# A change to a kernel

A Trainium2 kernel in raw Bass. Each change is traced through the code before it is run; then its result is given, and at the end why.

## The inputs

From the reference program:

~~~python
kernel_name = 'mk_flamingo_gated_d1_seqx_r4_573a83'
~~~

The reference program's inputs, by name, type and shape:

~~~text
x: float32 [16, 128, 256]
ctx_1024: float32 [16, 128, 256]
g_xattn: float32 [1]
g_ffn: float32 [1]
L0_xattn_Wq: float32 [256, 256]
L0_xattn_bq: float32 [256]
L0_xattn_Wk: float32 [256, 256]
L0_xattn_bk: float32 [256]
L0_xattn_Wv: float32 [256, 256]
L0_xattn_bv: float32 [256]
L0_xattn_Wo: float32 [256, 256]
L0_xattn_bo: float32 [256]
L0_ffn_Wg: float32 [256, 16]
L0_ffn_W1: float32 [16, 256, 512]
L0_ffn_b1: float32 [16, 512]
L0_ffn_W11: float32 [16, 256, 512]
L0_ffn_b11: float32 [16, 512]
L0_ffn_W2: float32 [16, 512, 256]
L0_ffn_b2: float32 [16, 256]
L0_ffn_Ws1: float32 [256, 1024]
L0_ffn_bs1: float32 [1024]
L0_ffn_Ws11: float32 [256, 1024]
L0_ffn_bs11: float32 [1024]
L0_ffn_Ws2: float32 [1024, 256]
L0_ffn_bs2: float32 [256]
~~~

## The kernel

This version passes the check below. Parts that the changes do not touch are left out, as marked.

~~~python
from contextlib import ExitStack
import concourse.bass as bass
from concourse import mybir
P = 128
F32 = mybir.dt.float32
F32R = mybir.dt.float32r
I32 = mybir.dt.int32
U32 = mybir.dt.uint32
ALU = mybir.AluOpType
ACT = mybir.ActivationFunctionType
AX = mybir.AxisListType
TILES = 16
D = 256
DC = D // P
# ... lines 15 to 21 left out
E = 16
# ... lines 23 to 29 left out
PAIRS = TILES // 2
UNITS = 4
TOKENS = TILES * P
TOPK = 2
BLOCKS = (TOPK * TOKENS + E * (P - 1)) // P
# ... lines 35 to 38 left out
ITEMS = E + 2
USLOTS = 2
WSLOTS = 3
UCOLS = 2 * DC * HID
DCOLS = HC * D
BCOLS = 2 * HID + D
# ... lines 45 to 55 stand in the diff
C_IT = C_IB + BLOCKS
CONSTS = C_IT + TILES
B_Q, B_K, B_V, B_S1, B_S11 = 0, DC, 2 * DC, 3 * DC, 3 * DC + SC
BIASES = 3 * DC + 2 * SC
def flamingo_layer(nc, x, ctx_t, attn_w, col_bias, bo, g_xattn, g_ffn, w_gate, up_w, down_w, expert_bias,
                   bs2, consts, out):
    es = ExitStack()
    with es:
        def sb(name, shape, dt=F32):
            return es.enter_context(nc.sbuf_tensor(name, shape, dt))
        def sem(name):
            return es.enter_context(nc.semaphore(name))
# ... lines 68 to 70 left out
        mid = es.enter_context(nc.psum_tensor("mid", [P, 2, 512], F32))
# ... lines 72 to 74 left out
        const = sb("const", [P, CONSTS])
        ident = const[:, C_ID:C_ID + P]
# ... lines 77 to 81 left out
        xfT_hi = sb("xfT_hi", [P, DC, TOKENS], F32R)
# ... lines 83 to 86 left out
        dring = sb("dring", [P, WSLOTS, DCOLS])
        bring = sb("bring", [P, WSLOTS, BCOLS])
        xsT_hi = sb("xsT_hi", [P, 2, D], F32R)
        xsT_lo = sb("xsT_lo", [P, 2, D], F32R)
# ... lines 91 to 97 stand in the diff
        oh = sb("oh", [P, PAD + TILES, E])
        run = sb("run", [P, 2, PAD + TILES, E])
        pre = sb("pre", [P, 2, E // 2 + E])
        pos_f = sb("pos_f", [P, TOPK, TILES])
        pos = sb("pos", [P, TOPK, TILES], U32)
        gate = sb("gate", [P, TOPK, TILES])
# ... lines 104 to 106 left out
        blk_end = sb("blk_end", [P, E], I32)
# ... lines 108 to 110 left out
        def part(cols):
# ... lines 112 to 114 left out
        kblk = part(2 * RH * CTX).rearrange("p (s h k) -> p s h k", s=2, h=RH)
        probs = part(2 * HG * CTX).rearrange("p (s h k) -> p s h k", s=2, h=HG)
        pT = part(2 * 4 * P).rearrange("p (g h q) -> p g h q", g=2, h=4)
        wqkvo = part(4 * DC * D).rearrange("p (w c n) -> p w c n", w=4, c=DC)
        vpad = part(2 * UNITS * HG * CW).rearrange("p (s u h c) -> p s u h c", s=2, u=UNITS, h=HG)
        xn = part(2 * D).rearrange("p (b n) -> p b n", b=2)
        xnT = part(DC * 2 * P).rearrange("p (c n) -> p c n", c=DC)
        ctxT = part(DC * 2 * CTX).rearrange("p (c n) -> p c n", c=DC)
        ctxT_1 = part(DC * 2 * CTX).rearrange("p (c n) -> p c n", c=DC)
        qT = part(DC * 2 * P).rearrange("p (c n) -> p c n", c=DC)
        kT = part(DC * 2 * CTX).rearrange("p (c n) -> p c n", c=DC)
        outT = part(UNITS * P).rearrange("p (u q) -> p u q", u=UNITS)
        bo_bc = part(D)
        bo_g = part(D)
        taken[0] = 0
        gshT = part(2 * HC * 512).rearrange("p (s c n) -> p s c n", s=2, c=HC)
        sil = part(2 * 512).rearrange("p (s n) -> p s n", s=2)
        rt = part(4 * TILES * E).rearrange("p (i n) -> p i n", i=4)
        blk_cmp = part(BLOCKS * E).rearrange("p (b e) -> p b e", e=E)
        taken[0] -= (4 * TILES + BLOCKS) * E
        blocks_at = taken[0]
        hb1 = part(2 * HID).rearrange("p (s n) -> p s n", s=2)
        hb11 = part(2 * HID).rearrange("p (s n) -> p s n", s=2)
        gg = part(2 * HID).rearrange("p (s n) -> p s n", s=2)
        gT = part(2 * HID).rearrange("p (s c n) -> p s c n", s=2, c=HC)
        xs = part(XBUFS * D).rearrange("p (s n) -> p s n", s=XBUFS)
        ysb = part(2 * D).rearrange("p (s n) -> p s n", s=2)
        raw = part(2 * UCOLS).rearrange("p (s n) -> p s n", s=2)
# ... lines 143 to 145 left out
        last_bank = (last, work, mid[:, 0, :], mid[:, 1, :])
        raw_first = dring[:, 1:WSLOTS, :].rearrange("p s n -> p (s n)")
        yg_a = xf_all[:, :, :].rearrange("p (t k) n -> p t k n", k=TOPK)
        yg_b = arena[:, blocks_at:blocks_at + GATHERS * TOPK * D].rearrange("p (t k n) -> p t k n", t=GATHERS, k=TOPK)
        xfs = sb("xfs", [P, 2, D])
        xfT = sb("xfT", [P, DC, 2 * P])
# ... lines 152 to 155 left out
        ve1 = sb("ve1", [P, 2])
        ve2 = sb("ve2", [P, 2])
        rs1 = sb("rs1", [P, 2])
        rs2 = sb("rs2", [P, 2])
        mhalf = sb("mhalf", [P, 1])
# ... lines 161 to 171 left out
        xfT_ready = sem("xfT_ready")
# ... lines 173 to 186 left out
        raw_first_loaded = sem("raw_first_loaded")
# ... lines 188 to 197 left out
        xfT_hi_kept = sem("xfT_hi_kept")
# ... lines 199 to 207 left out
        ln1_var = sem("ln1_var")
        ln1_rstd = sem("ln1_rstd")
# ... lines 210 to 228 left out
        heads_copied = sem("heads_copied")
        o_ps = sem("o_ps")
        o_taken = sem("o_taken")
        xf_ready = sem("xf_ready")
# ... lines 233 to 238 stand in the diff
        rank_taken = sem("rank_taken")
        table_ready = sem("table_ready")
        pos_ready = sem("pos_ready")
        gate_exp_in = sem("gate_exp_in")
# ... lines 243 to 284 left out
        LAST = PAIRS - 1
        @block.sync
        def _(sp):
            sp.dma_start(x_all[:, 0:2, :], x[:, 0:2, :]).then_inc(x_head_loaded, 16)
            sp.dma_start(const[:, :], consts).then_inc(const_loaded, 16)
# ... lines 290 to 299 left out
            sp.dma_start(wg_pad[:, :, 0:E], w_gate).then_inc(wg_loaded, 16)
            def load_raw(i):
                sp.dma_start(raw[:, i % 2, :], up_w[i]).then_inc(raw_odd if i % 2 else raw_even, 16)
            def load_down(i):
                done = w_odd if i % 2 else w_even
                sp.dma_start(dring[:, i % WSLOTS, :], down_w[i]).then_inc(done, 16)
                if 0 < i <= E:
# ... lines 307 to 315 left out
            sp.dma_start(raw_first, up_w[0]).then_inc(raw_first_loaded, 16)
# ... lines 317 to 325 left out
            sp.dma_start(raw_first, up_w[1]).then_inc(raw_odd, 16)
# ... lines 327 to 334 left out
            sp.wait_ge(scattered, 16 * TILES * TOPK)
# ... lines 336 to 338 left out
            for i in range(3, ITEMS):
# ... lines 340 to 344 left out
                else:
                    end = sp.value_load(blk_end[0:1, bass.ds(i - WSLOTS - 1, 1)], min_val=1, max_val=BLOCKS)
                    sp.wait_ge(y_ready, end)
# ... lines 348 to 353 left out
        def _(pe):
            mm, tr = nc.tensor.matmul, nc.tensor.transpose
# ... lines 356 to 427 left out
            def router(j):
                pe.wait_ge(xfT_ready, j + 1)
# ... lines 430 to 434 left out
            def pair(j, slot, ahead, ahead2, behind):
                for u in range(UNITS):
                    if behind and u == 0:
                        pe.wait_ge(lg_taken, j - 1) if not isinstance(j, int) or j > 1 else pe.wait_ge(xnT_ready, j + 2)
                        project_out(j - 1, 0)
                    if u < 2:
                        scores(j, u + 2)
                    elif ahead:
                        scores(j + 1, u - 2)
                    if behind and u == 1:
                        pe.wait_ge(kT_ready, DC * j + 2 * DC) if ahead else pe.wait_ge(o_taken, 2 * j - 1)
                        project_out(j - 1, 1)
                    if not behind and u == 0:
                        pe.wait_ge(v_copied, j + 2)
                        project_xnT(j + 1)
                    if ahead and behind and u == 2:
                        pe.wait_ge(qT_ready, DC * j + 2 * DC)
                        project_v(j + 1)
                    if ahead2 and u == 3:
                        pe.wait_ge(xfT_ready, j) if behind else pe.wait_ge(qT_ready, DC * j + 2 * DC)
                        project_xnT(j + 2)
                    transpose_probs(j, u)
                    if ahead and u == 0:
                        pe.wait_ge(o_taken, 2 * j - 1) if behind else pe.wait_ge(xnT_ready, j + 2)
                        project_k(j + 1)
                    if ahead and u == 1:
                        pe.wait_ge(o_taken, 2 * j) if behind else pe.wait_ge(kT_ready, DC * j + 2 * DC)
                        project_q(j + 1)
                    if behind and u == 2:
                        pe.wait_ge(v_copied, j + 2) if ahead else pe.wait_ge(o_taken, 2 * j)
                        transpose_xf(j - 1)
                    if behind and u == 3:
                        if ahead2:
                            pe.wait_ge(xnT_ready, j + 3)
                        router(j - 1)
                    weigh_values(j, u, slot)
            pe.wait_ge(const_loaded, 16)
            project_xnT(0, mid[:, 0, :])
# ... lines 473 to 476 left out
            project_v(0, mid[:, 1, :])
# ... lines 478 to 483 left out
            pair(0, 0, True, True, False)
            pair(1, 1, True, True, True)
            with pe.Fori(1, LAST // 2) as i:
                for q in range(2):
                    pair(2 * i + q, q, True, True, True)
            pair(LAST - 1, 0, True, False, True)
            pair(LAST, 1, False, False, True)
            def shared_up(s, c, halves=range(2)):
# ... lines 492 to 496 left out
                x_hi = [xfT_hi[:, k, GROUP * P * g:GROUP * P * (g + 1)] for k in range(DC)]
                x_lo = [xfT_lo[:, k, GROUP * P * g:GROUP * P * (g + 1)] for k in range(DC)]
                for w in halves:
                    for k in range(DC):
                        o = (w * DC + k) * HID + c * P
                        w_hi, w_lo = u_hi[:, slot, o:o + P], u_lo[:, slot, o:o + P]
                        mm(big[:, c % 2, w, :], w_hi, x_hi[k], start=(k == 0), stop=False)
                        mm(big[:, c % 2, w, :], w_hi, x_lo[k], start=False, stop=False)
                        i = mm(big[:, c % 2, w, :], w_lo, x_hi[k], start=False, stop=(k == DC - 1))
# ... lines 506 to 510 left out
            def shared_down(s, tiles=range(GROUP)):
                slot = (ITEMS - 1) % WSLOTS if s >= TILES // GROUP else 0
                for t in tiles:
# ... lines 514 to 516 left out
                    for c in range(HC):
                        if t == 0:
                            pe.wait_ge(gsh_ready, HC * s + c + 1)
                        i = mm(zbank[t % 2][:, 0:D], gshT[:, s % 2, c, t * P:(t + 1) * P], dring[:, slot, c * D:(c + 1) * D],
                               start=(c == 0), stop=(c == HC - 1))
                    i.then_inc(z_ps, 1)
            pe.wait_ge(lg_taken, LAST)
            project_out(LAST, 0)
            project_out(LAST, 1, last)
# ... lines 526 to 529 left out
            pe.wait_ge(o_taken, 2 * LAST + 2)
            transpose_xf(LAST)
            shared_up(0, 1, [1])
            router(LAST)
# ... lines 534 to 542 stand in the diff
            shared_up(1, 1)
            shared_up(1, 2)
            shared_up(1, 3)
            pe.wait_ge(w_even, 32)
            shared_down(0)
            pe.wait_ge(xfT_kept, PAIRS)
# ... lines 549 to 552 left out
            def item_of(b):
                return pe.value_load(blk_item[0:1, bass.ds(b, 1)], min_val=1, max_val=E)
            def transpose_rows(b, q):
                pe.wait_ge(xs_loaded[q], 4 * (b - q) + 16)
                if not (isinstance(b, int) and b < 1):
# ... lines 558 to 561 left out
            def up(b, p):
# ... lines 563 to 568 left out
                if not (isinstance(b, int) and b < 2):
                    pe.wait_ge(h_taken, b - 1)
                for w in range(2):
                    for k in range(DC):
                        o = (w * DC + k) * HID
                        x_hi, x_lo = xsT_hi[:, p, k * P:(k + 1) * P], xsT_lo[:, p, k * P:(k + 1) * P]
                        mm(big[:, p, w, :], x_hi, u_hi[:, slot, o:o + HID], start=(k == 0), stop=False)
                        mm(big[:, p, w, :], x_hi, u_lo[:, slot, o:o + HID], start=False, stop=False)
                        i = mm(big[:, p, w, :], x_lo, u_hi[:, slot, o:o + HID], start=False, stop=(k == DC - 1))
                i.then_inc(up_ps, 1)
            def transpose_hidden(b, p):
                pe.wait_ge(g_ready, b + 1)
                if not (isinstance(b, int) and b < 1):
                    pe.wait_ge(gT_ready, b)
                for c in range(HC):
                    i = tr(mid[:, 0, c * P:(c + 1) * P], gg[:, p, c * P:(c + 1) * P], ident)
                i.then_inc(gt_ps, 1)
            def down(b, p):
                slot = pe.snap(item_of(b) % WSLOTS)
                pe.wait_ge(gT_ready, b + 1)
                if not (isinstance(b, int) and b < 1):
                    pe.wait_ge(y_ready, b)
                for c in range(HC):
                    i = mm(mid[:, 1, 0:D], gT[:, p, c, :], dring[:, slot, c * D:(c + 1) * D], start=(c == 0), stop=(c == HC - 1))
                i.then_inc(down_ps, 1)
            pe.wait_ge(table_ready, 1)
            pe.wait_ge(rank_taken, 1)
            pe.wait_ge(z_taken, 3 * GROUP)
            def slot(n, q, rows, ahead):
                p = q % 2
                if ahead:
# ... lines 600 to 617 left out
            with pe.Fori(1, LOOPED // 4) as i:
# ... lines 619 to 629 left out
            def last_down(n):
# ... lines 631 to 638 left out
                for t in range(GROUP):
# ... lines 640 to 643 left out
                    mm(last_bank[t][:, 0:D], g_hi, w_hi, start=(c == 0), stop=False)
                    mm(last_bank[t][:, 0:D], g_hi, w_lo, start=False, stop=False)
                    i = mm(last_bank[t][:, 0:D], g_lo, w_hi, start=False, stop=(c == HC - 1))
                    if c == HC - 1:
                        i.then_inc(z_ps, 1)
                    elif t == GROUP - 1:
# ... lines 650 to 656 left out
        def _(act):
# ... lines 658 to 661 left out
            def exps(j, u):
                n = 4 * j + u
                act.wait_ge(negmax_ready, n + 1)
                if not (isinstance(n, int) and n < 2):
# ... lines 666 to 670 left out
            def copy_probs(j, u):
                n = 4 * j + u
                if not (isinstance(n, int) and n < 1):
                    act.wait_ge(av_ready, n)
                for g in range(1 if isinstance(j, int) and j == LAST and u > 0 else 2):
                    act.wait_ge(pt_ready, 2 * n + g + 1)
                    nc.scalar.activation(pT[:, g, :, :].rearrange("p h q -> p (h q)"), mid[:, g, :], ACT.Copy) \
                        .then_inc(pt_copied, 1)
            def copy_heads(j, u):
                n = 4 * j + u
# ... lines 681 to 692 stand in the diff
                        exps(j + 1, u - 2)
                    copy_heads(j, u)
                    if u == 2 and ahead2:
                        load_context(j + 2)
# ... lines 697 to 707 stand in the diff
                nc.scalar.activation(u_hi[:, 1, part], raw_first[:, part], ACT.Copy).then_inc(next_hi, 1)
            def shared_silu(s, c):
                n = HC * s + c
                o = B_S1 + HC * (s // (TILES // GROUP)) + c
# ... lines 712 to 721 left out
            def silu(b, p):
                act.wait_ge(h1_ready, b + 1)
                if isinstance(b, int) and b < 1:
# ... lines 725 to 728 left out
            def copy_hidden(b, p):
                act.wait_ge(gt_ps, b + 1)
                if not (isinstance(b, int) and b < 2):
                    act.wait_ge(down_ps, b - 1)
                nc.scalar.activation(gT[:, p, :, :].rearrange("p c n -> p (c n)"), mid[:, 0, :], ACT.Copy).then_inc(gT_ready, 1)
            def load_rows(b, q):
                act.wait_ge(xs_ps, b - XBUFS + 1)
                act.dma_start(xs[:, q, :], sorted_x[bass.ds(b * P, P), :]).then_inc(xs_loaded[q], 16)
            def store_rows(b, p):
                act.wait_ge(y_ready, b + 1)
                act.dma_start(sorted_y[bass.ds(b * P, P), :], ysb[:, p, :]).then_inc(y_st_odd if p else y_st_even, 16)
            def slot(n, q, rows, store, ahead):
                if rows:
                    load_rows(n + AHEAD, (q + AHEAD) % XBUFS)
                if ahead:
# ... lines 744 to 747 left out
            act.wait_ge(scattered, 16 * TILES * TOPK)
# ... lines 749 to 756 left out
            with act.Fori(1, LOOPED // 4) as i:
# ... lines 758 to 761 left out
            def round_hidden(n):
# ... lines 763 to 766 left out
                nc.scalar.activation(gs_hi[:, n % 2, :], gshT[:, h % 2, c, :], ACT.Copy).then_inc(gs_hi_ready, 1)
# ... lines 768 to 778 left out
        def _(dve):
# ... lines 780 to 782 left out
            def link(ins):
                links[0] += 1
                ins.then_inc(dve_step, 1)
                dve.wait_ge(dve_step, base[0] + links[0])
            def carry():
                v.memset(carrier[:, :], 0.0)
            def norm_var(src, mv, ve, b, done):
# ... lines 790 to 793 left out
                v.tensor_scalar(ve[:, b:b + 1], mv[:, b, 1:2], EPS, None, ALU.add).then_inc(done, 1)
            def ln1_stats(j, b):
                norm_var(x_all[:, 2 * j + b, :], mv1, ve1, b, ln1_var)
            def ln1_apply(j, b):
                dve.wait_ge(ln1_rstd, 2 * j + b + 1)
                if not (isinstance(j, int) and j < 1):
                    dve.wait_ge(xnT_ps, j)
                v.tensor_scalar(xn[:, b, :], x_all[:, 2 * j + b, :], mv1[:, b, 0:1], rs1[:, b:b + 1],
                                ALU.subtract, ALU.mult).then_inc(xn_ready, 1)
            def add_attention(j, b, bank=work):
# ... lines 804 to 806 left out
                v.scalar_tensor_tensor(out=x_all[:, n, :], in0=bank[:, 0:D], scalar=tanh_g[:, 0:1], in1=x_all[:, n, :],
                                       op0=ALU.mult, op1=ALU.add).then_inc(o_taken, 1)
# ... lines 809 to 812 left out
            def ln2_apply(j, b):
                n = 2 * j + b
                dve.wait_ge(ln2_rstd, n + 1)
                if not (isinstance(j, int) and j < 1):
                    dve.wait_ge(xf_kept, 32 * j)
                v.tensor_scalar(xfs[:, b, :], x_all[:, n, :], mv2[:, b, 0:1], rs2[:, b:b + 1],
                                ALU.subtract, ALU.mult).then_inc(xf_ready, 1)
# ... lines 820 to 824 left out
            def row_inv(j, u):
                n = 4 * j + u
                dve.wait_ge(exps_done, n + 1)
                if not (isinstance(n, int) and n < 2):
                    dve.wait_ge(probs_ready, n - 1)
                v.reciprocal(rinv[:, u % 2, :], rsum[:, u % 2, :]).then_inc(rinv_ready, 1)
            def normalise_upper(j, u):
                dve.wait_ge(rinv_ready, 4 * j + u + 1)
                v.tensor_tensor(probs[:, u % 2, 4:HG, :], probs[:, u % 2, 4:HG, :],
                                rinv[:, u % 2, 4:HG].unsqueeze(2).to_broadcast([P, HG - 4, CTX]), ALU.mult).then_inc(upper_ready, 1)
            def copy_upper(j, u):
                n = 4 * j + u
                dve.wait_ge(av_ready, n)
                dve.wait_ge(pt_ready, 2 * n + 2)
                v.tensor_copy(pT[:, 1, :, :].rearrange("p h q -> p (h q)"), mid[:, 1, :]).then_inc(pt_copied, 1)
            def copy_xnT(j, bank=work):
                dve.wait_ge(xnT_ps, j + 1)
                if not (isinstance(j, int) and j < 1):
                    dve.wait_ge(q_ps, j)
                v.tensor_copy(xnT.rearrange("p c n -> p (c n)"), bank[:, :]).then_inc(xnT_ready, 1)
            def copy_k(j):
                dve.wait_ge(k_ps, j + 1)
                if not (isinstance(j, int) and j < 1):
                    dve.wait_ge(kblk_ready, 4 * j)
                for m in range(DC):
                    v.tensor_scalar(kT[:, m, :], work[:, m * 2 * P:(m + 1) * 2 * P], bias[:, B_K + m:B_K + m + 1], None, ALU.add) \
                        .then_inc(kT_ready, 1)
            def copy_q(j, bank=work):
                dve.wait_ge(q_ps, j + 1)
                if not (isinstance(j, int) and j < 1):
                    dve.wait_ge(scores_ready, 4 * j)
                for m in range(DC):
                    v.tensor_scalar(qT[:, m, :], bank[:, m * 2 * P:(m + 1) * 2 * P], bias[:, B_Q + m:B_Q + m + 1], SCALE,
                                    ALU.add, ALU.mult).then_inc(qT_ready, 1)
            def copy_v(j, slot, bank=work):
                dve.wait_ge(v_ps, j + 1)
                if not (isinstance(j, int) and j < 2):
# ... lines 862 to 864 left out
            def copy_xfT(j):
                dve.wait_ge(xfT_ps, j + 1)
                if not (isinstance(j, int) and j < 1):
                    dve.wait_ge(lg_ps, j)
                    dve.wait_ge(xfT_kept, j)
                v.tensor_copy(xfT[:, :, :].rearrange("p c n -> p (c n)"), work[:, :]).then_inc(xfT_ready, 1)
            def choose_copy(j):
                dve.wait_ge(lg_ps, j + 1)
                v.tensor_copy(logits[:, :, :], work[:, 0:2 * P].rearrange("p (b e) -> p b e", b=2)[:, :, 0:E]) \
# ... lines 874 to 879 stand in the diff
                link(ins)
# ... lines 881 to 905 stand in the diff
                return ins
            def last_slot(u):
                j = LAST
                if u < 2:
                    add_attention(j - 1, u)
                if u == 0:
                    row_max(j, 2)
# ... lines 913 to 924 stand in the diff
                    ln2_apply(j - 1, 1)
                if u == 2:
                    row_inv(j, 3)
                    normalise_upper(j, 3)
                    copy_xfT(j - 1)
# ... lines 930 to 932 left out
            def pair(j, slot, ahead, behind, ahead2):
                for u in range(UNITS):
                    final = isinstance(j, int) and j == LAST
                    if final:
                        last_slot(u)
                        continue
                    if behind and u < 2:
                        add_attention(j - 1, u)
                    if ahead2 and u == 3:
                        copy_xnT(j + 2)
                    if u < 2:
                        row_max(j, u + 2)
                    elif ahead:
                        row_max(j + 1, u - 2)
                    if u < UNITS - 1:
                        row_inv(j, u + 1)
                    elif ahead:
                        row_inv(j + 1, 0)
                    if not behind and u == 0:
                        copy_xnT(j + 1)
                    if behind and u < 2:
                        ln2_stats(j - 1, u)
                    if ahead2 and u == 0:
                        ln1_stats(j + 2, 0)
                    if ahead and u < 2:
                        (copy_k, copy_q)[u](j + 1)
                    if ahead2 and u == 1:
# ... lines 960 to 975 stand in the diff
            v.memset(oh[:, 0:PAD, :], 0.0)
            v.memset(run[:, :, 0:PAD, :], 0.0)
            v.memset(pre[:, :, :], 0.0)
            v.memset(mhalf[:, :], -0.5).then_inc(half_ready, 1)
# ... lines 980 to 986 left out
            copy_xnT(0, mid[:, 0, :])
# ... lines 988 to 994 left out
            copy_v(0, 0, mid[:, 1, :])
# ... lines 996 to 999 left out
            copy_v(1, 1)
            row_inv(0, 0)
            dve.wait_ge(x_loaded, 16)
            dve.wait_ge(tanh_ready, 1)
# ... lines 1004 to 1010 stand in the diff
                    pair(2 * i + q, q, True, True, True)
            assert links[0] - before == LINKS, links[0] - before
            base[0] = (LAST // 2 - 2) * LINKS
            pair(LAST - 1, 0, True, True, False)
            pair(LAST, 1, False, True, False)
            def copy_rows(b, p):
                dve.wait_ge(xs_ps, b + 1)
                if not (isinstance(b, int) and b < 2):
# ... lines 1019 to 1022 left out
            def shared_hidden(s, chunks):
                for c in chunks:
# ... lines 1025 to 1029 left out
                    v.scalar_tensor_tensor(out=gshT[:, s % 2, c, :], in0=big[:, c % 2, 1, :], scalar=bias[:, o:o + 1],
                                           in1=sil[:, c % 2, :], op0=ALU.add, op1=ALU.mult).then_inc(gsh_ready, 1)
            def add_shared(s, tiles=range(GROUP)):
                h, g = divmod(s, TILES // GROUP)
                for t in tiles:
# ... lines 1035 to 1038 left out
                        dve.wait_ge(combined, min(tile + 1, TILES - GROUP - 1) if g == 2 else tile + 1)
                    bank = last_bank[t] if h > 0 else zbank[t % 2]
                    v.scalar_tensor_tensor(out=x_all[:, tile, :], in0=bank[:, 0:D], scalar=tanh_g[:, 1:2],
                                           in1=x_all[:, tile, :], op0=ALU.mult, op1=ALU.add).then_inc(z_taken, 1)
                    dve.wait_ge(z_taken, n + 1)
# ... lines 1044 to 1058 stand in the diff
                return rt[:, i, :].rearrange("p (t e) -> p t e", t=TILES)
            ROUND = float(1 << 23)
            AT = E // 2
            dve.wait_ge(totals_ps, 1)
            link(v.tensor_scalar(cnt[:, 0, :], mid[:, 1, 0:E], P / 2 - 0.5, 1.0 / P, ALU.add, ALU.mult))
            link(v.tensor_scalar(cnt[:, 1, :], cnt[:, 0, :], ROUND, None, ALU.add))
            link(v.tensor_scalar(pre[:, 0, AT:], cnt[:, 1, :], -ROUND, 1.0, ALU.add, ALU.max))
            cur, step = 0, 1
            while step < E:
                link(v.tensor_tensor(pre[:, 1 - cur, AT:], pre[:, cur, AT:], pre[:, cur, AT - step:AT + E - step], ALU.add))
# ... lines 1069 to 1079 stand in the diff
            v.tensor_copy(pos[:, :, :], pos_f[:, :, :]).then_inc(pos_ready, 1)
            shared_hidden(1, [0])
            v.tensor_copy(blk_end[:, :], ends)
            link(v.tensor_tensor(blk_cmp[:, :, :], ends.unsqueeze(1).to_broadcast([P, BLOCKS, E]),
                                 const[:, C_IB:C_IB + BLOCKS].unsqueeze(2).to_broadcast([P, BLOCKS, E]), ALU.is_le))
            link(v.tensor_reduce(blk_f[:, :], blk_cmp[:, :, :], AX.X, ALU.add))
            v.tensor_scalar(blk_item[:, :], blk_f[:, :], float(E - 1), 1.0, ALU.min, ALU.add).then_inc(table_ready, 1)
            def next_lo(n):
                part = slice(n * UCOLS // NEXT_PIECES, (n + 1) * UCOLS // NEXT_PIECES)
                dve.wait_ge(next_hi, n + 1)
                return v.tensor_tensor(u_lo[:, 1, part], raw_first[:, part], u_hi[:, 1, part], ALU.subtract)
            next_lo(0)
            for n in range(1, NEXT_PIECES):
                shared_hidden(1, [n])
                ins = next_lo(n)
            ins.then_inc(split_done, 1)
# ... lines 1096 to 1105 left out
            link(v.tensor_scalar(gtmp[:, 2, :], gtmp[:, 1, :], 1.0, None, ALU.add))
            link(v.reciprocal(gtmp[:, 0, :], gtmp[:, 2, :]))
            link(v.tensor_scalar(gate[:, 0, :], gtmp[:, 0, :], tanh_g[:, 1:2], None, ALU.mult))
            v.tensor_tensor(gate[:, 1, :], gate[:, 0, :], gtmp[:, 1, :], ALU.mult).then_inc(gates_ready, 1)
            def slot_of(b):
                item = dve.value_load(blk_item[0:1, bass.ds(b, 1)], min_val=1, max_val=E)
                return dve.snap(item % WSLOTS)
            def add_biases(b, p):
                slot = slot_of(b)
                dve.wait_ge(up_ps, b + 1)
                if not (isinstance(b, int) and b < 2):
                    dve.wait_ge(s_ready, b - 1)
                    dve.wait_ge(g_ready, b - 1)
                v.tensor_tensor(hb1[:, p, :], big[:, p, 0, :], bring[:, slot, 0:HID], ALU.add).then_inc(h1_ready, 1)
                v.tensor_tensor(hb11[:, p, :], big[:, p, 1, :], bring[:, slot, HID:2 * HID], ALU.add).then_inc(h_taken, 1)
            def hidden(b, p):
                dve.wait_ge(s_ready, b + 1)
                dve.wait_ge(h_taken, b + 1)
                if not (isinstance(b, int) and b < 2):
                    dve.wait_ge(gt_ps, b - 1)
                v.tensor_tensor(gg[:, p, :], last[:, :], hb11[:, p, :], ALU.mult).then_inc(g_ready, 1)
            def add_out_bias(b, p):
                slot = slot_of(b)
                dve.wait_ge(down_ps, b + 1)
                if not (isinstance(b, int) and b < 2):
                    dve.wait_ge(y_st_odd if p else y_st_even, 8 * (b - p))
                v.tensor_tensor(ysb[:, p, :], mid[:, 1, 0:D], bring[:, slot, 2 * HID:BCOLS], ALU.add).then_inc(y_ready, 1)
            dve.wait_ge(table_ready, 1)
            def slot(n, q, rows, ahead):
                p = q % 2
                if ahead:
# ... lines 1137 to 1139 left out
                if ahead:
# ... lines 1141 to 1151 left out
            with dve.Fori(1, LOOPED // 4) as i:
# ... lines 1153 to 1164 left out
            def combine(t):
                n, yg = t % GATHERS, yg_b if t >= GATHERS else yg_a
                dve.wait_ge(gathered[t // GROUP], 32 * GROUP)
                link(v.scalar_tensor_tensor(out=x_all[:, t, :], in0=yg[:, n, 0, :], scalar=gate[:, 0, t:t + 1], in1=x_all[:, t, :],
                                            op0=ALU.mult, op1=ALU.add))
                v.scalar_tensor_tensor(out=x_all[:, t, :], in0=yg[:, n, 1, :], scalar=gate[:, 1, t:t + 1], in1=x_all[:, t, :],
                                       op0=ALU.mult, op1=ALU.add).then_inc(combined, 1)
# ... lines 1172 to 1190 left out
                    combine(TILES - 2)
                if h > 0 and c == 1 and n not in (9, 13):
                    add_shared(3 + h)
            add_shared(7)
# ... lines 1195 to 1205 stand in the diff
                    pool.wait_ge(xf_ready, 2 * j)
                g.tensor_tensor(rs2[:, b:b + 1], ve2[:, b:b + 1], mhalf[:, :], ALU.pow).then_inc(ln2_rstd, 1)
            def spread_keys(j, u):
                b, m = divmod(u, 2)
# ... lines 1210 to 1212 left out
                if not (isinstance(n, int) and n < 2):
                    pool.wait_ge(scores_ready, n - 1)
                g.tensor_tensor(kblk[:, u % 2, :, :],
                                kT[:, m, b * CTX:(b + 1) * CTX].unsqueeze(1).to_broadcast([P, RH, CTX]),
                                head_mask[:, :].unsqueeze(2).to_broadcast([P, RH, CTX]), ALU.mult) \
                    .then_inc(kblk_ready, 1)
            def bias_x(j):
                pool.wait_ge(xn_ready, 2 * j + 2)
                rows = x_all[:, bass.ds(2 * j, 2), :]
                g.tensor_tensor(rows, rows, bo_g.unsqueeze(1).to_broadcast([P, 2, D]), ALU.add).then_inc(x_biased, 1)
            def normalise(j, u):
                n = 4 * j + u
                pool.wait_ge(rinv_ready, n + 1)
                heads = 4 if isinstance(j, int) and j == LAST and u > 0 else HG
# ... lines 1227 to 1238 stand in the diff
                pool.wait_ge(hi_done, before + 1)
# ... lines 1240 to 1249 stand in the diff
                        normalise(j, u + 1)
                    elif ahead:
# ... lines 1252 to 1273 stand in the diff
            spread_keys(0, 0)
            spread_keys(0, 1)
            spread_keys(0, 2)
            pool.wait_ge(bo_loaded, 16)
            pool.wait_ge(tanh_ready, 1)
# ... lines 1279 to 1293 stand in the diff
            pool.wait_ge(zeroed, 16 * ZDMAS)
            for t in range(TILES):
                for k in range(TOPK):
                    g.indirect_dma_start(out=sorted_x, out_offset=bass.IndirectOffsetOnAxis(ap=pos[:, k, t:t + 1], axis=0),
                                         in_=xf_all[:, t, :], in_offset=None).then_inc(scattered, 16)
                if t % GROUP == GROUP - 1:
                    pool.wait_ge(scattered, 16 * TOPK * (t + 1))
# ... lines 1301 to 1303 left out
            split(PIECES, raw[:, 0, :], 0, 0, 1)
            pool.wait_ge(table_ready, 1)
            def split_expert(i, slot):
                pool.wait_ge(raw_odd if slot else raw_even, 8 * i + (8 if slot else 0))
                end = pool.value_load(blk_end[0:1, bass.ds(i - USLOTS - 1, 1)], min_val=1, max_val=BLOCKS)
                pool.wait_ge(up_ps, end)
                g.tensor_tensor(pool_mark[:, :], mhalf[:, :], mhalf[:, :], ALU.mult)
                split(PIECES + i - 2, raw[:, slot, :], slot, 0, 1)
            with pool.Fori(0, (E - 2) // 2) as i:
# ... lines 1313 to 1316 left out
            g.tensor_tensor(bs2_bc[:, :], bs2_bc[:, :], tanh_g[:, 1:2].to_broadcast([P, D]), ALU.mult).then_inc(bs2_ready, 1)
            pool.wait_ge(bs2_ready, 1)
            pool.wait_ge(z_taken, TILES)
            for t in range(0, TILES, GROUP):
                rows = x_all[:, t:t + GROUP, :]
                g.tensor_tensor(rows, rows, bs2_bc[:, :].unsqueeze(1).to_broadcast([P, GROUP, D]), ALU.add).then_inc(bs2_added, 1)
# ... lines 1323 to 1329 left out
            for t in range(TILES):
                yg = yg_b if t >= GATHERS else yg_a
                for k in range(TOPK):
                    g.indirect_dma_start(out=yg[:, t % GATHERS, k, :], out_offset=None, in_=sorted_y,
                                         in_offset=bass.IndirectOffsetOnAxis(ap=pos[:, k, t:t + 1], axis=0)) \
                        .then_inc(gathered[t // GROUP], 16)
                if t % GROUP == GROUP - 1:
                    pool.wait_ge(gathered[t // GROUP], 16 * TOPK * GROUP)
def kernel(x, ctx_1024, g_xattn, g_ffn, L0_xattn_Wq, L0_xattn_bq, L0_xattn_Wk, L0_xattn_bk, L0_xattn_Wv, L0_xattn_bv,
# ... lines 1339 to 1350 left out
    def expert_rows(w):
        w = np.asarray(w)
        return w.reshape(E, w.shape[1] // P, P, w.shape[2]).transpose(0, 2, 1, 3).reshape(E, P, -1)
    expert_up = np.concatenate([expert_rows(w) for w in (L0_ffn_W1, L0_ffn_W11)], axis=2)
    halves = [slice(h * HID, (h + 1) * HID) for h in range(HALVES)]
# ... lines 1356 to 1363 left out
    consts[:, C_TRI:C_TRI + P] = i[:, None] < i[None, :]
    consts[:, C_ONE:C_ONE + P] = 1
    consts[:, C_HM:C_HM + HG] = i[:, None] // DH == np.arange(HG)[None, :]
    consts[:, C_IE:C_IE + E] = np.arange(E)
    consts[:, C_IB:C_IB + BLOCKS] = np.arange(BLOCKS)
    consts[:, C_IT:C_IT + TILES] = np.arange(TILES) * P
    ins = {
        "x": np.asarray(x).transpose(1, 0, 2),
        "ctx_t": np.asarray(ctx_1024).reshape(PAIRS, 2 * CTX, DC, P).transpose(0, 3, 2, 1),
# ... lines 1373 to 1386 left out
~~~

## The check

Each version is built for the chip and then run in the instruction-level simulator with its race detector on. The run must end, and the outputs must be finite and agree with the reference within bounds. A version can fail by a data race, a semaphore race, a deadlock, NaN or inf, wrong values, a read of memory that it has not written, or a refusal by the build. The simulator fills memory that was never written with NaN and refuses most reads of bytes that still belong to an earlier tile.

## Change 1, to the kernel above

~~~diff
--- before.py
+++ after.py
@@ -45,11 +45,11 @@
 ZROWS = WSLOTS * DCOLS // D
 ZDMAS = -(-BLOCKS // ZROWS)
 GROUP = 4
-PIECES = UNITS * (PAIRS - 4)
+PIECES = 2 * (PAIRS - 4)
 GATHERS = 8
 NEXT_PIECES = 4
 PAD = TILES // 2
-EARLY = 2 * (PAIRS - 3)
+EARLY = 2 * (PAIRS - 1)
 C_ID, C_TRI, C_ONE, C_HM = 0, P, 2 * P, 3 * P
 C_IE = C_HM + HG
 C_IB = C_IE + E
@@ -91,7 +91,7 @@
         logits = sb("logits", [P, 2, E])
         top8 = sb("top8", [P, 2, 8])
         idx8 = sb("idx8", [P, 2, 8], U32)
-        idxf = sb("idxf", [P, TOPK, 2])
+        idxf = sb("idxf", [P, TOPK, TILES])
         chosen = sb("chosen", [P, TOPK, TILES, E])
         top2 = sb("top2", [P, TOPK, TILES])
         cnt = sb("cnt", [P, 2, E])
@@ -233,6 +233,8 @@
         xf_kept = sem("xf_kept")
         lg_ps = sem("lg_ps")
         lg_taken = sem("lg_taken")
+        choice_ready = sem("choice_ready")
+        choice_kept = sem("choice_kept")
         onehots_ready = sem("onehots_ready")
         rank_ps = sem("rank_ps")
         totals_ps = sem("totals_ps")
@@ -534,9 +536,7 @@
             shared_up(0, 2)
             pe.wait_ge(onehots_ready, 1)
             mm(mid[:, 1, 0:E], const[:, C_ONE:C_ONE + P], run[:, 0, PAD + TILES - 1, :], start=True, stop=True).then_inc(totals_ps, 1)
-            mm(mid[:, 0, 0:TILES * E], const[:, C_TRI:C_TRI + P], oh[:, PAD:, :].rearrange("p t e -> p (t e)"), start=True, stop=False)
-            mm(mid[:, 0, 0:TILES * E], const[:, C_ONE:C_ONE + P], run[:, 0, PAD - 1:PAD + TILES - 1, :].rearrange("p t e -> p (t e)"),
-               start=False, stop=True).then_inc(rank_ps, 1)
+            mm(mid[:, 0, 0:E], const[:, C_TRI:C_TRI + P], run[:, 0, PAD + TILES - 1, :], start=True, stop=True).then_inc(rank_ps, 1)
             shared_up(0, 3)
             pe.wait_ge(xfT_kept, 4)
             shared_up(1, 0)
@@ -681,12 +681,17 @@
                 act.wait_ge(av_ready, n + 1)
                 nc.scalar.activation(outT[:, u, :], last[:, 0:P], ACT.Identity, bias=bias[:, B_V + u % 2:B_V + u % 2 + 1]) \
                     .then_inc(heads_copied, 1)
+            def round_xfT(j):
+                act.wait_ge(xfT_ready, j + 1)
+                nc.scalar.activation(xfT_hi[:, :, bass.ds(2 * P * j, 2 * P)], xfT[:, :, :], ACT.Copy).then_inc(xfT_hi_kept, 1)
             def load_context(j):
                 act.wait_ge(v_ps, j)
                 act.dma_start(ctxT, ctx_t[j]).then_inc(ctx_loaded, 16)
-            def pair(j, ahead, ahead2):
+            def pair(j, ahead, ahead2, behind2):
                 for u in range(UNITS):
                     copy_probs(j, u)
+                    if behind2 and u == 0:
+                        round_xfT(j - 2)
                     if u < 2:
                         exps(j, u + 2)
                     elif ahead:
@@ -697,11 +702,12 @@
             act.wait_ge(bias_loaded, 16)
             exps(0, 0)
             exps(0, 1)
-            pair(0, True, True)
-            with act.Fori(1, LAST - 1) as j:
-                pair(j, True, True)
-            pair(LAST - 1, True, False)
-            pair(LAST, False, False)
+            pair(0, True, True, False)
+            pair(1, True, True, False)
+            with act.Fori(2, LAST - 1) as j:
+                pair(j, True, True, True)
+            pair(LAST - 1, True, False, True)
+            pair(LAST, False, False, True)
             act.wait_ge(raw_odd, 16)
             for n in range(NEXT_PIECES):
                 part = slice(n * UCOLS // NEXT_PIECES, (n + 1) * UCOLS // NEXT_PIECES)
@@ -874,6 +880,8 @@
                     .then_inc(lg_taken, 1)
             def choose(j):
                 dve.wait_ge(lg_taken, j + 1)
+                if not (isinstance(j, int) and j < 1):
+                    dve.wait_ge(choice_kept, j if not isinstance(j, int) else min(j, LAST - 1))
                 carry()
                 for b in range(2):
                     ins = v.max(top8[:, b, :], logits[:, b, :])
@@ -881,25 +889,26 @@
                 carry()
                 for b in range(2):
                     ins = v.max_index(idx8[:, b, :], top8[:, b, :], logits[:, b, :])
-                link(ins)
-                v.tensor_copy(top2[:, :, bass.ds(2 * j, 2)], top8[:, :, 0:TOPK].rearrange("p b k -> p k b"))
-                link(v.tensor_copy(idxf[:, :, :], idx8[:, :, 0:TOPK].rearrange("p b k -> p k b")))
-                link(v.tensor_tensor(chosen[:, :, bass.ds(2 * j, 2), :],
-                                     const[:, C_IE:C_IE + E].unsqueeze(1).unsqueeze(1).to_broadcast([P, TOPK, 2, E]),
-                                     idxf[:, :, :].unsqueeze(3).to_broadcast([P, TOPK, 2, E]), ALU.is_equal))
+                ins.then_inc(choice_ready, 1)
+            def take_choice(j):
+                dve.wait_ge(choice_ready, j + 1)
+                v.tensor_copy(top2[:, :, 2 * j:2 * j + 2], top8[:, :, 0:TOPK].rearrange("p b k -> p k b"))
+                link(v.tensor_copy(idxf[:, :, 2 * j:2 * j + 2], idx8[:, :, 0:TOPK].rearrange("p b k -> p k b")))
             def marks(first, end):
-                return v.tensor_tensor(oh[:, PAD + first:PAD + end, :], chosen[:, 0, first:end, :], chosen[:, 1, first:end, :], ALU.add)
+                link(v.tensor_tensor(chosen[:, :, first:end, :],
+                                     const[:, C_IE:C_IE + E].unsqueeze(1).unsqueeze(1).to_broadcast([P, TOPK, end - first, E]),
+                                     idxf[:, :, first:end].unsqueeze(3).to_broadcast([P, TOPK, end - first, E]), ALU.is_equal))
+                link(v.tensor_tensor(oh[:, PAD + first:PAD + end, :], chosen[:, 0, first:end, :], chosen[:, 1, first:end, :], ALU.add))
             def count_early():
-                link(marks(0, EARLY))
                 src, cur, step = oh, 1, 1
                 while step < EARLY:
                     link(v.tensor_tensor(run[:, cur, PAD:PAD + EARLY, :], src[:, PAD:PAD + EARLY, :],
                                          src[:, PAD - step:PAD + EARLY - step, :], ALU.add))
                     src, cur, step = run[:, cur], 1 - cur, 2 * step
                 assert cur == 1
-            def count(j):
-                link(marks(2 * j, 2 * j + 2))
-                for t in (2 * j, 2 * j + 1):
+            def count_last():
+                marks(EARLY, TILES)
+                for t in range(EARLY, TILES):
                     ins = v.tensor_tensor(run[:, 0, PAD + t, :], run[:, 0, PAD + t - 1, :], oh[:, PAD + t, :], ALU.add)
                     if t < TILES - 1:
                         link(ins)
@@ -913,12 +922,12 @@
                     row_inv(j, 1)
                     normalise_upper(j, 1)
                     ln2_stats(j - 1, 0)
-                    count(j - 2)
                     row_max(j, 3)
                     row_inv(j, 2)
                     normalise_upper(j, 2)
+                    copy_upper(j, 1)
                     ln2_apply(j - 1, 0)
-                else:
+                elif u > 1:
                     copy_upper(j, u)
                 if u == 1:
                     ln2_stats(j - 1, 1)
@@ -960,16 +969,14 @@
                         ln1_stats(j + 2, 1)
                     if behind and u < 2:
                         ln2_apply(j - 1, u)
-                    if isinstance(j, int) and j == LAST - 1 and u == 1:
-                        count_early()
                     if ahead2 and u == 1:
                         ln1_apply(j + 2, 0)
                     if ahead and behind and u == 2:
                         copy_v(j + 1, 1 - slot)
+                    if behind and u == 2:
+                        copy_xfT(j - 1)
                     if ahead2 and u == 2:
                         ln1_apply(j + 2, 1)
-                    if behind and u == 2:
-                        copy_xfT(j - 1)
                     if behind and u == 3:
                         choose_copy(j - 1)
                         choose(j - 1)
@@ -1004,7 +1011,7 @@
             pair(0, 0, True, False, True)
             pair(1, 1, True, True, True)
             before = links[0]
-            LINKS = 2 * (2 * 2 + 2 * 2 + 4)
+            LINKS = 2 * (2 * 2 + 2 * 2 + 1)
             with dve.Fori(1, LAST // 2) as i:
                 base[0] = (i - 1) * LINKS
                 for q in range(2):
@@ -1044,15 +1051,19 @@
             for b in range(2):
                 add_attention(LAST, b, last if b else work)
                 ln2_stats(LAST, b)
-            count(LAST - 1)
+            take_choice(LAST - 1)
             for b in range(2):
                 ln2_apply(LAST, b)
+            dve.wait_ge(choice_kept, LAST - 1)
+            marks(0, EARLY)
             shared_hidden(0, [0])
             copy_xfT(LAST)
+            count_early()
             shared_hidden(0, [1])
             choose_copy(LAST)
             choose(LAST)
-            count(LAST).then_inc(onehots_ready, 1)
+            take_choice(LAST)
+            count_last().then_inc(onehots_ready, 1)
             v.tensor_tensor(gtmp[:, 0, :], top2[:, 1, :], top2[:, 0, :], ALU.subtract).then_inc(gate_exp_in, 1)
             shared_hidden(0, [2])
             def r3(i):
@@ -1069,11 +1080,11 @@
                 cur, step = 1 - cur, 2 * step
             ends, starts = pre[:, cur, AT:], pre[:, cur, AT - 1:AT + E - 1]
             dve.wait_ge(rank_ps, 1)
-            ins = v.scalar_tensor_tensor(out=r3(0), in0=starts.unsqueeze(1).to_broadcast([P, TILES, E]), scalar=float(P),
-                                         in1=mid[:, 0, 0:TILES * E].rearrange("p (t e) -> p t e", t=TILES), op0=ALU.mult, op1=ALU.add)
-            ins.then_inc(rank_taken, 1)
+            v.scalar_tensor_tensor(out=cnt[:, 0, :], in0=starts, scalar=float(P), in1=mid[:, 0, 0:E], op0=ALU.mult, op1=ALU.add) \
+                .then_inc(rank_taken, 1)
             shared_hidden(0, [3])
             dve.wait_ge(rank_taken, 1)
+            link(v.tensor_tensor(r3(0), run[:, 0, PAD - 1:PAD + TILES - 1, :], cnt[:, 0, :].unsqueeze(1).to_broadcast([P, TILES, E]), ALU.add))
             prod = rt[:, 1:1 + TOPK, :].rearrange("p k (t e) -> p k t e", t=TILES)
             link(v.tensor_tensor(prod, chosen[:, :, :, :], r3(0).unsqueeze(1).to_broadcast([P, TOPK, TILES, E]), ALU.mult))
             link(v.tensor_reduce(pos_f[:, :, :].rearrange("p k t -> p (k t)"), prod.rearrange("p k t e -> p (k t) e"), AX.X, ALU.add))
@@ -1195,11 +1206,12 @@
         @block.gpsimd
         def _(pool):
             g = nc.gpsimd
-            def rstd1(j, b):
-                pool.wait_ge(ln1_var, 2 * j + b + 1)
+            def rstd1(j, tiles=slice(0, 2)):
+                pool.wait_ge(ln1_var, 2 * j + tiles.stop)
                 if not (isinstance(j, int) and j < 1):
                     pool.wait_ge(xn_ready, 2 * j)
-                g.tensor_tensor(rs1[:, b:b + 1], ve1[:, b:b + 1], mhalf[:, :], ALU.pow).then_inc(ln1_rstd, 1)
+                n = tiles.stop - tiles.start
+                g.tensor_tensor(rs1[:, tiles], ve1[:, tiles], mhalf[:, :].to_broadcast([P, n]), ALU.pow).then_inc(ln1_rstd, n)
             def rstd2(j, b):
                 pool.wait_ge(ln2_var, 2 * j + b + 1)
                 if not (isinstance(j, int) and j < 1):
@@ -1227,12 +1239,19 @@
                 g.tensor_tensor(probs[:, u % 2, 0:heads, :], probs[:, u % 2, 0:heads, :],
                                 rinv[:, u % 2, 0:heads].unsqueeze(2).to_broadcast([P, heads, CTX]), ALU.mult).then_inc(probs_ready, 1)
             def keep_xfT(j):
-                pool.wait_ge(xfT_ready, j + 1)
                 part = bass.ds(2 * P * j, 2 * P)
-                g.tensor_tensor(xfT_hi[:, :, part], xfT[:, :, :], const[:, C_ONE:C_ONE + 1].unsqueeze(2).to_broadcast([P, DC, 2 * P]),
-                                ALU.mult).then_inc(xfT_hi_kept, 1)
+                if isinstance(j, int) and j >= LAST - 1:
+                    pool.wait_ge(xfT_ready, j + 1)
+                    g.tensor_tensor(xfT_hi[:, :, part], xfT[:, :, :],
+                                    const[:, C_ONE:C_ONE + 1].unsqueeze(2).to_broadcast([P, DC, 2 * P]),
+                                    ALU.mult).then_inc(xfT_hi_kept, 1)
                 pool.wait_ge(xfT_hi_kept, j + 1)
                 g.tensor_tensor(xfT_lo[:, :, part], xfT[:, :, :], xfT_hi[:, :, part], ALU.subtract).then_inc(xfT_kept, 1)
+            def keep_choice(j):
+                pool.wait_ge(choice_ready, j + 1)
+                part = bass.ds(2 * j, 2)
+                g.tensor_copy(top2[:, :, part], top8[:, :, 0:TOPK].rearrange("p b k -> p k b"))
+                g.tensor_copy(idxf[:, :, part], idx8[:, :, 0:TOPK].rearrange("p b k -> p k b")).then_inc(choice_kept, 1)
             def split(before, source, slot, part, parts):
                 n = bass.ds(part * (UCOLS // parts), UCOLS // parts)
                 g.tensor_copy(u_hi[:, slot, n], source[:, n]).then_inc(hi_done, 1)
@@ -1240,10 +1259,15 @@
                 ins = g.tensor_tensor(u_lo[:, slot, n], source[:, n], u_hi[:, slot, n], ALU.subtract)
                 if isinstance(part, int) and part == parts - 1:
                     ins.then_inc(split_done, 1)
-            def pair(j, ahead, behind, ahead2, split_first=None):
+            def pair(j, ahead, behind, ahead2, behind2, split_first=False):
+                def piece(n):
+                    pool.wait_ge(raw_first_loaded, 16)
+                    split(2 * (j - 2) + n, raw_first, 0, 2 * (j - 2) + n, PIECES)
                 for u in range(UNITS):
                     if u == 0:
                         spread_keys(j, UNITS - 1)
+                        if split_first:
+                            piece(0)
                     elif ahead:
                         spread_keys(j + 1, u - 1)
                     if u < UNITS - 1:
@@ -1252,22 +1276,20 @@
                         normalise(j + 1, 0)
                     if behind and u < 2:
                         rstd2(j - 1, u)
+                    if behind2 and u == 0:
+                        keep_xfT(j - 2)
+                        keep_choice(j - 2)
                     if ahead2 and u == 1:
-                        for b in range(2):
-                            rstd1(j + 2, b)
+                        rstd1(j + 2)
                     if u == 2:
                         bias_x(j)
-                    if behind and u == 3:
-                        keep_xfT(j - 1)
-                    if split_first == 0:
-                        pool.wait_ge(raw_first_loaded, 16)
-                        split(UNITS * (j - 2) + u, raw_first, 0, UNITS * (j - 2) + u, PIECES)
+                        if split_first:
+                            piece(1)
             pool.wait_ge(half_ready, 1)
             g.memset(dring[:, :, :], 0.0).then_inc(xs_zero, 1)
             for b in range(2):
-                rstd1(0, b)
-            for b in range(2):
-                rstd1(1, b)
+                rstd1(0, slice(b, b + 1))
+            rstd1(1)
             pool.wait_ge(const_loaded, 16)
             g.tensor_tensor(head_mask[:, :], const[:, C_HM:C_HM + RH], const[:, C_HM + RH:C_HM + HG], ALU.add).then_inc(mask_ready, 1)
             pool.wait_ge(mask_ready, 1)
@@ -1279,15 +1301,16 @@
             g.tensor_tensor(bo_g, bo_bc, tanh_g[:, 0:1].to_broadcast([P, D]), ALU.mult).then_inc(bo_ready, 1)
             normalise(0, 0)
             pool.wait_ge(bo_ready, 1)
-            pair(0, True, False, True)
-            pair(1, True, True, True)
-            with pool.Fori(2, LAST - 2) as j:
-                pair(j, True, True, True, 0)
-            pair(LAST - 2, True, True, True, 0)
-            pair(LAST - 1, True, True, False)
-            pair(LAST, False, True, False)
+            pair(0, True, False, True, False)
+            pair(1, True, True, True, False)
+            with pool.Fori(2, LAST - 1) as j:
+                pair(j, True, True, True, True, True)
+            pair(LAST - 1, True, True, False, True)
+            pair(LAST, False, True, False, True)
+            keep_xfT(LAST - 1)
             for b in range(2):
                 rstd2(LAST, b)
+            pool.wait_ge(onehots_ready, 1)
             keep_xfT(LAST)
             pool.wait_ge(pos_ready, 1)
             pool.wait_ge(xf_kept, 16 * TILES)
~~~

### Trace

1. Hunks in order.
- PIECES 16→8 (PAIRS = 8), EARLY 10→14.
- `idxf` grows to [P, TOPK, TILES].
- New semaphores `choice_ready` and `choice_kept`.
- PE: the rank matmuls on `mid[:, 0]` become one, [P, E] wide.
- ACT: new `round_xfT`, flag `behind2`, pair 1 unrolled.
- DVE: `choose` split into `choose`, `take_choice`, `marks`; `count_last`; `last_slot` copies; `copy_xfT` moved before `ln1_apply(j + 2, 1)`; LINKS changed; tail reordered; position arithmetic changed.
- Pool: `rstd1` takes a slice, `keep_xfT` mostly subtracts, new `keep_choice`, two split pieces per pair, pairs 2 to LAST-2 all in one Fori.

2. Rank arithmetic. `C_TRI` holds `i[:, None] < i[None, :]`. Multiplied with `run[:, 0, PAD + TILES - 1, :]`, it gives for partition p and expert e the tokens of partitions below p over all tiles. `r3(0)` then adds `run[:, 0, PAD - 1:PAD + TILES - 1, :]`, the same partition's earlier tiles. Tokens of one expert are therefore numbered partition first and tile second, without duplicates. `starts` times P is added through `cnt[:, 0, :]`, whose earlier reader finished behind a `link`. Rows land in a different order inside an expert, but scatter and gather share `pos`, so values hold.

3. Prefix counts with EARLY = 14. Steps are 1, 2, 4, 8, written to run[1], run[0], run[1], run[0]. After that cur = 1, which meets `assert cur == 1`. The lowest index is PAD - 8 = 0, inside the zeroed pad. `count_last` covers tiles 14 and 15 and returns the unlinked last instruction for `onehots_ready`. The matmuls wait on `onehots_ready`, so the counting closes.

4. Choice handoff. `keep_choice(j - 2)` runs for j = 2 to 7, so pairs 0 to 5 and `choice_kept` ends at 6 = LAST - 1. `choose(j)` waits for `choice_kept` ≥ j in DVE pair j + 1, u = 3; the matching `keep_choice(j - 1)` is in Pool pair j + 1, u = 0. For j = 3 that is value 3 from `keep_choice(2)` in Pool pair 4. `choose(6)` and `choose(7)` both wait for 6. Pairs 6 and 7 go through `take_choice`, which waits `choice_ready` 7 and 8. `marks(0, 14)` comes after the wait for 6 and the linked copy of pair 6. Every `idxf` column has its writer.

5. Does `keep_xfT` form a cycle with `copy_xfT`? `copy_xfT(j)` sits in DVE pair j + 1, u = 2 and waits `xfT_kept` ≥ j. `keep_xfT(j - 1)` is in Pool pair j + 1, u = 0, and needs `xfT_hi_kept` ≥ j from `round_xfT(j - 1)` in ACT pair j + 1, u = 0. That needs `xfT_ready` ≥ j from the previous DVE pair. At j = 3 the values are 3, 3 and 3, all produced in time. For pairs 6 and 7 Pool makes the high half itself after `xfT_ready`. `keep_xfT(7)` comes after `onehots_ready`; the DVE runs `copy_xfT(LAST)` before that increment, and `copy_xfT(LAST)` needs only `xfT_kept` 7 from `keep_xfT(6)`, which is ahead of it. No cycle.

6. `rstd1`. In the steady pair `ln1_stats(j + 2, 1)` stands on the DVE before `ln1_apply(j + 2, 0)`, so waiting for both variances is satisfiable. `xn_ready` ≥ 2(j + 2) covers the earlier applies. One increment of 2 serves waits of 2j + 1 and 2j + 2. The prologue on the DVE between the memsets and `copy_xnT(0, ...)` is left out, so `rstd1(1)` there cannot be checked further. Whether a compute increment of 2 is encodable is thinly covered: the Trainium skill's overview page lists compute semaphores as stepping by 1, without naming a refusal.

7. LINKS. Per pair: two `ln2_stats` and two `ln1_stats` at two links each, plus one in `choose` after `v.max`. That is 9, doubled to 18, the new constant. The three other links of `choose` left the loop.

8. Pool split, one piece at a time. `piece(n)` calls `split(2 * (j - 2) + n, raw_first, 0, 2 * (j - 2) + n, PIECES)`. Trips: j = 2 gives parts 0 and 1, j = 3 gives 2 and 3, j = 5 gives 6 and 7. The Fori end is exclusive, since pair LAST - 1 = 6 follows separately, as the old Fori(2, 5) was followed by pair 5. Eight parts cover UCOLS. `pool.wait_ge(hi_done, before + 1)` gets 1 to 8, and the later `split(PIECES, ...)` waits for 9. Data coverage and `hi_done` agree.

9. Does the final piece still signal completion? `split` ends with `if isinstance(part, int) and part == parts - 1: ins.then_inc(split_done, 1)`. Before the change, `pair(LAST - 2, True, True, True, 0)` was called with the Python integer 5. Its u = 3 piece had part 4 * 3 + 3 = 15 = PIECES - 1, so it incremented `split_done` once. After the change, j = 5 is a trip of `with pool.Fori(2, LAST - 1) as j`, so j is a loop register value and `2 * (j - 2) + n` is an expression, not an int. The `isinstance` test is false when the body is emitted. The unrolled pairs 0, 1, 6 and 7 leave `split_first` False. No call on `raw_first` carries the increment.

10. Could another instruction supply it? Printed increments of `split_done` are the DVE's `ins.then_inc(split_done, 1)` after `next_lo` and the later whole-buffer splits with part 0 of 1. The diff adds none. The DVE's increment fills slot 1 and needs `next_hi`, which ACT gives only after `raw_odd` 16, that is after SP's second load into `raw_first`. That load overwrites the source of the first split, and PE's `shared_up(0, ...)` reads `u_lo[:, slot, ...]` filled by it.

11. Who waits? The `pe` lines at the head of `shared_up` and `up`, and the SP lines before the reload of `raw_first`, are left out. Printed lines give the first split's last write only `split_done` as its own completion signal, and no hunk alters any wait on it. Absolute thresholds unchanged by the diff would all see a count one too low. With a threshold of 1 before `shared_up(0, 1, [1])`, PE stops; `totals_ps` and `rank_ps` never rise; the DVE stops at `dve.wait_ge(totals_ps, 1)`, Pool at `pos_ready`. The DVE increment that could raise the count lies behind that stop, so nothing breaks the circle. If the first consumer were not guarded by it, a later threshold would still be one short.

12. Remaining places. `last_slot` adds `copy_upper(j, 1)` in the u = 0 branch and skips u = 1, so the number of `pt_copied` steps is unchanged. Its waits `av_ready` 4j + 1 and `pt_ready` follow PE work of u = 0 and transposes needing `normalise_upper(j, 1)`, which is issued before. `keep_choice` copies on Pool are SBUF only, so no PSUM rule is touched.

13. Weighing. The counts, prefixes and handoffs close; the lost `split_done` increment does not. It is missing on every schedule, and the forecast is that waiters on it never proceed. A race on `u_lo` or `raw_first` would come first only if those unseen readers lacked that wait.

Verdict before the run: it deadlocks (chance of passing: 4 in 100).

### Result

The version deadlocked.

~~~text
DeadlockException: Deadlock detected!
simulate(): machine quiescent with 13 timeline(s) still parked — deadlock:
  Core 0: PL waits for DVE, DVE waits for SP, SP waits for PL.
  The program has branches, so an instruction said to be still to come may never run.
  Core 0: PL is stuck at I-7196 (EventSemaphore, just before kernel.py:1245): onehots_ready (Sem171) is 0 and must be >= 1. DVE I-5655 (TensorTensor, kernel.py:912) would add 1, but comes 28 instructions after I-5609, where DVE is stuck.
  Core 0: DVE is stuck at I-5609 (TensorScalarPtr, kernel.py:824): xf_kept (Sem166) is 192 and must be >= 224. SP I-108 (DMACopy, kernel.py:324) would add 16, but comes 1 instruction af
~~~

## Trying a fix

Step 9 found it: no first-split piece increments `split_done`. The message shows PL at `onehots_ready`, DVE at `xf_kept` 192 of 224, and SP waiting for PL, likely on `split_done`; the text is cut there. Pair LAST - 2 must be emitted with an integer.

~~~diff
--- before.py
+++ after.py
@@ -1304,6 +1304,7 @@
             pair(0, True, False, True, False)
             pair(1, True, True, True, False)
-            with pool.Fori(2, LAST - 1) as j:
+            with pool.Fori(2, LAST - 2) as j:
                 pair(j, True, True, True, True, True)
+            pair(LAST - 2, True, True, True, True, True)
             pair(LAST - 1, True, True, False, True)
             pair(LAST, False, True, False, True)
~~~

With j = 5 an integer, the second piece has part 7 = PIECES - 1, so the increment is emitted once. Trips 2 to 4 and the unrolled pair still cover parts 0 to 7 and `hi_done` 1 to 8. SP should then reach the DMA that lifts `xf_kept` to 224. The risk is a race or stop in the tail that the deadlock hid: the rank arithmetic and the late `keep_xfT(LAST)` have not run yet. Both close when traced over the printed lines, which favours a pass. Chance of passing: 86 in 100.

The patched version passed the check.

The run confirms the cure under the build, simulator and race detector, though not on a chip. The patch adds no wait, only the missing increment; it gives up the part of the change that folded pair LAST - 2 into the Fori, while two pieces per pair and everything else stay. The SP lines are left out and the message is cut, so SP's wait on `split_done` is not shown directly; it is inferred from the pass, since that increment is the only semaphore step that the patch adds. Moving the increment out of `split`, after the loop's last piece, would be another place to mend. The other hunks were not tested alone.

## Why change 1 failed

The deciding rule comes from the code: the guard `if isinstance(part, int) and part == parts - 1` is evaluated when the body is emitted, so the increment exists only for a Python integer. The kernel before the change was protected by its own unrolled `pair(LAST - 2, True, True, True, 0)`. The looped instruction simply does not carry the increment, so a chip would hang too.

The trace in hindsight. Step 9 decided it.

Step 11 is false on where the engines stop: "the DVE stops at `dve.wait_ge(totals_ps, 1)`, Pool at `pos_ready`". Both stop earlier, the DVE in `ln2_apply` for pair LAST and Pool at `onehots_ready`, because SP is in the ring. Step 11 assumed a PE threshold in left-out lines and did not follow SP's stores.

The result settles that a waiter holds the machine before any race on `u_lo` or `raw_first` is reported. Step 6's doubt about `.then_inc(ln1_rstd, n)` with 2 is settled for the build and simulator, since the patched version keeps it; for a chip it stays open. The 14-tile prefix of step 3, the `choice_kept` total of step 4, the LINKS of step 7 and the eight pieces of step 8 hold.

To carry over. When unrolled calls are folded into a hardware loop, check each `isinstance(..., int)` test inside the helpers: one that emits a semaphore increment for the last trip falls silent, so count that semaphore's increments again.
